# Mamba block: later z projections, and the gate's SiLU deferred into the tile's own scan with separate semaphores for u and z

A Trainium2 kernel in raw Bass, reviewed for correctness before it was run.

## The reference

~~~python
import numpy as np
import jax
import jax.numpy as jnp
def _softmax(x, axis=-1):
    return jax.nn.softmax(x, axis=axis)
def _gelu(x):
    return jax.nn.gelu(x, approximate=True)
def _silu(x):
    return jax.nn.silu(x)
def _sigmoid(x):
    return jax.nn.sigmoid(x)
def _layernorm(x, axis=-1, eps=1e-05):
    m = jnp.mean(x, axis=axis, keepdims=True)
    v = jnp.var(x, axis=axis, keepdims=True)
    return (x - m) / jnp.sqrt(v + eps)
def _scatter_add(tgt, idx, src, axis=0):
    return tgt.at[idx].add(src)
def _segment_sum(src, seg, n):
    return jax.ops.segment_sum(src, seg, n)
kernel_name = 'mk_seq_postln_d1_jaxref_r4_fc0ddc'
def setup_inputs(seed: int=0):
    np.random.seed(seed)
    _w = jnp.asarray
    def _L0_attn_setup():
        import jax, jax.numpy as jnp
        import numpy as np
        D_MODEL, D_STATE, D_CONV, D_INNER = (256, 16, 4, 512)
        BATCH, SEQ = (2, 512)
        key = jax.random.key(seed)
        ks = jax.random.split(key, 12)
        s = 0.02
        inp = {'x': jax.random.normal(ks[0], (BATCH, SEQ, D_MODEL), jnp.float32), 'W_in': jax.random.normal(ks[1], (D_MODEL, 2 * D_INNER), jnp.float32) * s, 'b_in': jnp.zeros((2 * D_INNER,), jnp.float32), 'conv_w': jax.random.normal(ks[2], (D_INNER, 1, D_CONV), jnp.float32) * s, 'conv_b': jnp.zeros((D_INNER,), jnp.float32), 'W_x': jax.random.normal(ks[3], (D_INNER, 2 * D_STATE), jnp.float32) * s, 'b_x': jnp.zeros((2 * D_STATE,), jnp.float32), 'W_dt': jax.random.normal(ks[4], (D_INNER, D_INNER), jnp.float32) * s, 'b_dt': jnp.zeros((D_INNER,), jnp.float32), 'A_log': jnp.log(jnp.tile(jnp.arange(1, D_STATE + 1, dtype=jnp.float32), (D_INNER, 1))), 'D': jnp.ones((D_INNER,), jnp.float32), 'W_out': jax.random.normal(ks[5], (D_INNER, D_MODEL), jnp.float32) * s, 'b_out': jnp.zeros((D_MODEL,), jnp.float32)}
        return inp
    _L0_attn_in = _L0_attn_setup()
    def _L0_ffn_setup():
        import jax, jax.numpy as jnp
        import numpy as np
        D_IN, D_HID = (256, 1024)
        def _ternary(key, shape):
            return jax.random.randint(key, shape, -1, 2).astype(jnp.float32)
        def _tlin(x, w, s):
            return jnp.einsum('bsi,oi->bso', x, w) * s
        key = jax.random.key(seed)
        ks = jax.random.split(key, 12)
        inv = lambda fan: 1.0 / np.sqrt(fan).astype(np.float32)
        return {'x': jax.random.normal(ks[0], (4, 512, D_IN), dtype=jnp.float32), 'w1_w': _ternary(ks[1], (D_HID, D_IN)), 'w1_s': jax.random.uniform(ks[2], (D_HID,), dtype=jnp.float32) * inv(D_IN), 'w2_w': _ternary(ks[3], (D_HID, D_IN)), 'w2_s': jax.random.uniform(ks[4], (D_HID,), dtype=jnp.float32) * inv(D_IN), 'h1_w': _ternary(ks[5], (D_HID, D_HID)), 'h1_s': jax.random.uniform(ks[6], (D_HID,), dtype=jnp.float32) * inv(D_HID), 'h2_w': _ternary(ks[7], (D_HID, D_HID)), 'h2_s': jax.random.uniform(ks[8], (D_HID,), dtype=jnp.float32) * inv(D_HID), 'w3_w': _ternary(ks[9], (D_IN, D_HID)), 'w3_s': jax.random.uniform(ks[10], (D_IN,), dtype=jnp.float32) * inv(D_HID)}
    _L0_ffn_in = _L0_ffn_setup()
    _d = {'L0_attn_x': _L0_attn_in['x'], 'L0_attn_W_in': _L0_attn_in['W_in'], 'L0_attn_b_in': _L0_attn_in['b_in'], 'L0_attn_conv_w': _L0_attn_in['conv_w'], 'L0_attn_conv_b': _L0_attn_in['conv_b'], 'L0_attn_W_x': _L0_attn_in['W_x'], 'L0_attn_b_x': _L0_attn_in['b_x'], 'L0_attn_W_dt': _L0_attn_in['W_dt'], 'L0_attn_b_dt': _L0_attn_in['b_dt'], 'L0_attn_A_log': _L0_attn_in['A_log'], 'L0_attn_D': _L0_attn_in['D'], 'L0_attn_W_out': _L0_attn_in['W_out'], 'L0_attn_b_out': _L0_attn_in['b_out'], 'L0_ffn_w1_w': _L0_ffn_in['w1_w'], 'L0_ffn_w1_s': _L0_ffn_in['w1_s'], 'L0_ffn_w2_w': _L0_ffn_in['w2_w'], 'L0_ffn_w2_s': _L0_ffn_in['w2_s'], 'L0_ffn_h1_w': _L0_ffn_in['h1_w'], 'L0_ffn_h1_s': _L0_ffn_in['h1_s'], 'L0_ffn_h2_w': _L0_ffn_in['h2_w'], 'L0_ffn_h2_s': _L0_ffn_in['h2_s'], 'L0_ffn_w3_w': _L0_ffn_in['w3_w'], 'L0_ffn_w3_s': _L0_ffn_in['w3_s']}
    _x0 = _d['L0_attn_x']
    _d['L0_attn_x'] = jax.random.normal(jax.random.fold_in(jax.random.key(seed), 1), (2, 4096, 256), dtype=_x0.dtype)
    del _x0
    return _d
def reference(L0_attn_x, L0_attn_W_in, L0_attn_b_in, L0_attn_conv_w, L0_attn_conv_b, L0_attn_W_x, L0_attn_b_x, L0_attn_W_dt, L0_attn_b_dt, L0_attn_A_log, L0_attn_D, L0_attn_W_out, L0_attn_b_out, L0_ffn_w1_w, L0_ffn_w1_s, L0_ffn_w2_w, L0_ffn_w2_s, L0_ffn_h1_w, L0_ffn_h1_s, L0_ffn_h2_w, L0_ffn_h2_s, L0_ffn_w3_w, L0_ffn_w3_s):
    def _L0_attn_ref(x, W_in, b_in, conv_w, conv_b, W_x, b_x, W_dt, b_dt, A_log, D, W_out, b_out):
        import jax, jax.numpy as jnp
        import numpy as np
        D_MODEL, D_STATE, D_CONV, D_INNER = (256, 16, 4, 512)
        BATCH, SEQ = (2, 512)
        d_inner, d_state = A_log.shape
        d_conv = conv_w.shape[-1]
        bsz, seq_len, _ = x.shape
        xz = x @ W_in + b_in
        xh, z = jnp.split(xz, 2, axis=-1)
        xc = jnp.transpose(xh, (0, 2, 1))
        xc = jax.lax.conv_general_dilated(xc, conv_w, window_strides=(1,), padding=[(d_conv - 1, 0)], dimension_numbers=('NCH', 'OIH', 'NCH'), feature_group_count=d_inner)
        xc = xc + conv_b[None, :, None]
        xh = jax.nn.silu(jnp.transpose(xc, (0, 2, 1)))
        A = -jnp.exp(A_log)
        x_dbl = xh @ W_x + b_x
        Bmat = x_dbl[..., d_state:]
        delta = jax.nn.softplus(xh @ W_dt + b_dt)
        def step(h, inp):
            d_t, b_t, u_t = inp
            dA = jnp.exp(d_t[:, :, None] * A)
            dBu = d_t[:, :, None] * b_t[:, None, :] * u_t[:, :, None]
            h = dA * h + dBu
            return (h, h.sum(-1))
        h0 = jnp.zeros((bsz, d_inner, d_state), x.dtype)
        _, ys = jax.lax.scan(step, h0, (jnp.swapaxes(delta, 0, 1), jnp.swapaxes(Bmat, 0, 1), jnp.swapaxes(xh, 0, 1)))
        y = jnp.swapaxes(ys, 0, 1) + xh * D
        y = y * jax.nn.silu(z)
        return y @ W_out + b_out
    def _L0_ffn_ref(x, w1_w, w1_s, w2_w, w2_s, h1_w, h1_s, h2_w, h2_s, w3_w, w3_s):
        import jax, jax.numpy as jnp
        import numpy as np
        D_IN, D_HID = (256, 1024)
        def _ternary(key, shape):
            return jax.random.randint(key, shape, -1, 2).astype(jnp.float32)
        def _tlin(x, w, s):
            return jnp.einsum('bsi,oi->bso', x, w) * s
        h = jax.nn.silu(_tlin(x, w1_w, w1_s)) * _tlin(x, w2_w, w2_s)
        h = jax.nn.gelu(_tlin(h, h1_w, h1_s), approximate=False)
        h = jax.nn.gelu(_tlin(h, h2_w, h2_s), approximate=False)
        return _tlin(h, w3_w, w3_s)
    x = L0_attn_x
    x = _layernorm(x + _L0_attn_ref(x, L0_attn_W_in, L0_attn_b_in, L0_attn_conv_w, L0_attn_conv_b, L0_attn_W_x, L0_attn_b_x, L0_attn_W_dt, L0_attn_b_dt, L0_attn_A_log, L0_attn_D, L0_attn_W_out, L0_attn_b_out), axis=-1)
    x = _layernorm(x + _L0_ffn_ref(x, L0_ffn_w1_w, L0_ffn_w1_s, L0_ffn_w2_w, L0_ffn_w2_s, L0_ffn_h1_w, L0_ffn_h1_s, L0_ffn_h2_w, L0_ffn_h2_s, L0_ffn_w3_w, L0_ffn_w3_s), axis=-1)
    return x
_drawn_inputs = setup_inputs
def setup_inputs(seed=0):
    import zlib
    import numpy as np
    out = dict(_drawn_inputs(seed))
    spreads = {'L0_attn_b_in': (0.0, 0.8),
     'L0_attn_conv_b': (0.0, 0.8),
     'L0_attn_b_x': (0.0, 0.8),
     'L0_attn_b_dt': (0.0, 0.8),
     'L0_attn_D': (1.0, 0.6),
     'L0_attn_b_out': (0.0, 0.8)}
    factors = {'L0_attn_W_in': 8.0,
     'L0_attn_conv_w': 8.0,
     'L0_attn_W_x': 8.0,
     'L0_attn_W_dt': 8.0,
     'L0_attn_A_log': 8.0,
     'L0_attn_W_out': 8.0,
     'L0_ffn_w1_w': 8.0,
     'L0_ffn_w1_s': 8.0,
     'L0_ffn_w2_w': 8.0,
     'L0_ffn_w2_s': 8.0,
     'L0_ffn_h1_w': 8.0,
     'L0_ffn_h1_s': 8.0,
     'L0_ffn_h2_w': 8.0,
     'L0_ffn_h2_s': 8.0,
     'L0_ffn_w3_w': 8.0,
     'L0_ffn_w3_s': 8.0}
    for name, (base, spread) in spreads.items():
        noise = np.random.default_rng([zlib.crc32(name.encode()), seed]).standard_normal(out[name].shape)
        drawn = base * np.exp(spread * noise) if base else spread * noise
        out[name] = jnp.asarray(drawn.astype(out[name].dtype))
    for name, factor in factors.items():
        out[name] = (out[name] * factor).astype(out[name].dtype)
    return out
~~~

## The kernel before

This version passed the check below.

Parts that the change does not touch are left out, as marked.

~~~python
from contextlib import ExitStack
import concourse.bass as bass
from concourse import mybir
F32 = mybir.dt.float32
F32R = mybir.dt.float32r
ALU = mybir.AluOpType
ACT = mybir.ActivationFunctionType
P = 128
T = 512
TB = T // P
LN_EPS = 1e-5
EXP_LN = "natural_log_exp_and_others"
def mamba_block(nc, w, x, x1, b_scratch):
    NBATCH, SEQ, DM = x.shape
    DI, NS = w["A_log"].shape
    NTAP = w["conv_w"].shape[2]
    G = DI // P
    KM = DM // P
    Q = 4
    NQ = NS // Q
    STEPS = NQ * G
    S = SEQ // T
    NPROJ = 2 * G
    NFRONT = KM + NPROJ + 1 + G
    FB = 3
    DVE_HALVES = (1, 2, 4, 5, 6, 8, 11, 13)
    POOL_HALVES = ()
    HALVES = tuple(sorted(DVE_HALVES + POOL_HALVES))
    PROJ_STEPS = (1, 2, 5, 6)
    TAP_STEP = 3
    CONV_STEP = 4
    SILU_STEP = 8
    B_STEP = 9
    DT_STEP = 11
    Y_GROUPS = 2
    OUT_STEPS = (3, 4)
    RES_STEPS = (4, 5)
    NORM_STEP = 7
    ROOT_STEP = 8
    SCALE_STEP = 9
    X_STEP = 10
    assert NBATCH == 2 and NFRONT % FB == 0 and STEPS == 16 and len(HALVES) % 2 == 0 and NPROJ == 2 * len(PROJ_STEPS)
    ctx = ExitStack()
    with ctx:
        def sb(name, shape, dt=F32):
            return ctx.enter_context(nc.sbuf_tensor(name, shape, dt))
        def sem(name):
            return ctx.enter_context(nc.semaphore(name))
        w_in = sb("w_in", [P, KM, 2 * DI])
        w_dt = sb("w_dt", [P, G, DI])
        w_b = sb("w_b", [P, G, NS])
        w_out = sb("w_out", [P, G, DM])
        b_in = sb("b_in", [P, NPROJ])
        conv_w = sb("conv_w", [P, G, NTAP])
        conv_b = sb("conv_b", [P, G])
        b_dt = sb("b_dt", [P, G])
        d_skip = sb("d_skip", [P, G])
        b_b = sb("b_b", [NS, 1])
        b_out = sb("b_out", [P, DM])
        a_log = sb("a_log", [P, G, NS])
        a_neg = sb("a_neg", [P, G, NS])
        ident = sb("ident", [P, P])
        x_tok = sb("x_tok", [P, 2, TB, DM])
        xT = sb("xT", [P, KM, T])
        xh_pad = sb("xh_pad", [P, G, NTAP - 1 + T])
        carry = sb("carry", [P, 2, G, NTAP - 1])
        u = sb("u", [P, 2, G, T])
        zs = sb("zs", [P, 2, G, T])
        dt_raw = sb("dt_raw", [P, T])
        dt_exp = sb("dt_exp", [P, T])
        dt_ln = sb("dt_ln", [P, T])
        dt_tmp = sb("dt_tmp", [P, T])
        delta = sb("delta", [P, 2, G, T])
        du = sb("du", [P, 2, G, T])
        b_rows = xT[0:NS, 0, :]
        b_all = sb("b_all", [P, NS, T])
        decay = sb("decay", [P, 2, Q, T])
        drive = sb("drive", [P, 2, Q, T])
        h = sb("h", [P, 2, Q, T])
        pairs = sb("pairs", [P, 2, Q // 2, T])
        state = sb("state", [P, 2, G, NS])
        r = sb("r", [P, TB, DM])
        stats = sb("stats", [P, TB, 6])
        mv = sb("mv", [P, TB, 2])
        rs = sb("rs", [P, 4, TB])
        ysum = [ctx.enter_context(nc.psum_tensor(f"ysum{g}", [P, T], F32)) for g in range(G)]
        front = [ctx.enter_context(nc.psum_tensor(f"front{i}", [P, T], F32)) for i in range(FB)]
        attn = ctx.enter_context(nc.psum_tensor("attn", [P, 2, DM], F32))
        weights_in = sem("weights_in")
        ident_zero = sem("ident_zero")
        ident_ready = sem("ident_ready")
        a_ready = sem("a_ready")
        a_exp = sem("a_exp")
        x_loaded = [sem(f"x_loaded{b}") for b in range(2)]
        front_full = sem("front_full")
        front_evac = sem("front_evac")
        first_tap = sem("first_tap")
        conv_done = sem("conv_done")
        carried = sem("carried")
        gates = sem("gates")
        act_chain = sem("act_chain")
        dve_chain = sem("dve_chain")
        delta_done = sem("delta_done")
        du_done = sem("du_done")
        b_stored = sem("b_stored")
        b_loaded = [sem(f"b_loaded{q}") for q in range(NQ)]
        decay_done = sem("decay_done")
        drive_done = sem("drive_done")
        scanned = sem("scanned")
        saved = sem("saved")
        h_summed = sem("h_summed")
        dve_halved = sem("dve_halved")
        pool_halved = sem("pool_halved")
        y_done = sem("y_done")
        y_evac = sem("y_evac")
        attn_full = sem("attn_full")
        x_used = sem("x_used")
        residual = sem("residual")
        rs_ln = sem("rs_ln")
        var_ready = sem("var_ready")
        x1_ready = sem("x1_ready")
        x1_stored = sem("x1_stored")
        sp_passed = sem("sp_passed")
        dve_passed = sem("dve_passed")
        SOFT = 4
        block = ctx.enter_context(nc.Block())
        weight_loads = [
            (w_in[:], w["W_in"].rearrange("(k p) n -> p k n", p=P)),
            (w_dt[:], w["W_dt"].rearrange("(k p) n -> p k n", p=P)),
            (w_b[:], w["W_x"].rearrange("(k p) n -> p k n", p=P)[:, :, NS:2 * NS]),
            (w_out[:], w["W_out"].rearrange("(k p) n -> p k n", p=P)),
            (b_in[:], w["b_in"].rearrange("(k p) -> p k", p=P)),
            (conv_w[:], w["conv_w"].rearrange("(k p) o t -> p k (o t)", p=P)),
            (conv_b[:], w["conv_b"].rearrange("(k p) -> p k", p=P)),
# ... lines 135 to 140 left out
        WEIGHTS = 16 * len(weight_loads)
# ... lines 142 to 149 left out
        def is_first(s, b):
            return isinstance(s, int) and s == 0 and b == 0
        def wait_halved(eng, n, i):
            steps, halved = (DVE_HALVES, dve_halved) if i in DVE_HALVES else (POOL_HALVES, pool_halved)
# ... lines 154 to 158 left out
        def halve(eng, i):
            slot = HALVES.index(i) % 2
            return eng.tensor_tensor(pairs[:, slot], h[:, i % 2, 0:Q // 2, :], h[:, i % 2, Q // 2:Q, :], ALU.add)
        def is_last(s, b):
            return isinstance(s, int) and s == S - 1 and b == 1
        def wait(eng, semaphore, value):
            if not (isinstance(value, int) and value <= 0):
                eng.wait_ge(semaphore, value)
        @block.sync
        def _(sp):
# ... lines 169 to 173 left out
            def move_b(n, between=lambda: None):
                for q in range(NQ):
                    wait(sp, b_loaded[q], 16 * n)
                wait(sp, front_evac, NFRONT * n + KM + NPROJ + 1)
                sp.dma_start(b_scratch, b_rows).then_inc(b_stored, 16)
                wait(sp, b_stored, 16 * n + 16)
# ... lines 180 to 195 left out
            def tile(s, b):
                n = 2 * s + b
                if not is_first(s, b):
                    store_x1(s if b == 1 else s - 1, 1 - b, n - 1)
                if is_last(s, b):
                    return
                def next_x():
                    if not (isinstance(s, int) and s == S - 1):
                        wait(sp, x_used, n + 1)
                        sp.sem_inc(sp_passed, 1)
# ... lines 206 to 210 left out
        @block.gpsimd
        def _(pool):
            nc.gpsimd.memset(ident[:], 0.0).then_inc(ident_zero, 1)
            pool.wait_ge(ident_zero, 1)
            nc.gpsimd.affine_select(out=ident[:], in_=ident[:], compare_op=ALU.not_equal, fill=1.0,
                                    base=0, pattern=[[-1, P]], channel_multiplier=1).then_inc(ident_ready, 1)
            def tile(s, b):
                n = 2 * s + b
                for q in range(NQ):
                    pool.wait_ge(b_loaded[q], 16 * n + 16)
                    for g in range(G):
                        i = q * G + g
                        if q == 0:
                            pool.wait_ge(du_done, G * n + g + 1)
                        for k in range(0, Q, 2):
                            wait(pool, scanned, Q * (STEPS * n + i - 2) + k + 2)
                            nc.gpsimd.tensor_tensor(
                                drive[:, i % 2, k:k + 2], b_all[:, q * Q + k:q * Q + k + 2, :],
                                du[:, b, g:g + 1, :].broadcast_to([P, 2, T]), ALU.mult
                            ).then_inc(drive_done, 1)
            for_tiles(pool, tile)
        @block.scalar
        def _(act):
            act.wait_ge(weights_in, WEIGHTS)
            act.preload_act_table_set(EXP_LN)
            nc.scalar.activation(a_neg[:], a_log[:], ACT.Exp).then_inc(a_exp, 1)
            def evacuate(n, i, dst, bias=None):
                act.wait_ge(front_full, NFRONT * n + i + 1)
                rows = dst.shape[0]
                if bias is None:
                    nc.scalar.copy(dst, front[i % FB][:rows, :]).then_inc(front_evac, 1)
                else:
                    nc.scalar.activation(dst, front[i % FB][:rows, :], ACT.Identity, bias=bias
                                         ).then_inc(front_evac, 1)
            def front_part(n, b, i, half):
                if i == 0:
                    wait(act, b_stored, 16 * n)
                    evacuate(n, half, xT[:, half, :])
                elif i in PROJ_STEPS:
                    first = 2 * PROJ_STEPS.index(i)
                    if first == G:
                        wait(act, attn_full, 2 * (n - 1))
                    j = first + half
                    if j < G:
                        if j == 0:
                            wait(act, conv_done, G * n)
                        evacuate(n, KM + j, xh_pad[:, j, NTAP - 1:], b_in[:, j:j + 1])
                    else:
                        evacuate(n, KM + j, zs[:, b, j - G, :], b_in[:, j:j + 1])
                elif i in (TAP_STEP, TAP_STEP + 1):
                    g = 2 * (i - TAP_STEP) + half
                    act.wait_ge(front_evac, NFRONT * n + KM + g + 1)
                    act.wait_ge(carried, 2 * n + 2)
                    wait(act, y_done, G * (n - 1))
                    nc.scalar.activation(u[:, b, g, :], xh_pad[:, g, 0:T], ACT.Identity,
                                         bias=conv_b[:, g:g + 1], scale=conv_w[:, g, 0:1]
                                         ).then_inc(first_tap, 1)
                elif i == SILU_STEP and half == 1:
                    act.wait_ge(front_evac, NFRONT * n + KM + NPROJ)
                    nc.scalar.activation(zs[:, b], zs[:, b], ACT.Silu).then_inc(gates, 1)
                    act.wait_ge(conv_done, G * n + G)
                    nc.scalar.activation(u[:, b], u[:, b], ACT.Silu).then_inc(gates, 1)
                    act.preload_act_table_set(EXP_LN)
                elif i == B_STEP and half == 1:
                    evacuate(n, KM + NPROJ, b_rows, b_b[:])
                elif DT_STEP <= i < DT_STEP + G and half == 1:
                    g = i - DT_STEP
                    wait(act, delta_done, G * n + g)
                    evacuate(n, KM + NPROJ + 1 + g, dt_raw[:], b_dt[:, g:g + 1])
                    act.wait_ge(front_evac, NFRONT * n + KM + NPROJ + 2 + g)
                    link = SOFT * (G * n + g)
                    nc.scalar.activation(dt_ln[:], dt_raw[:], ACT.Abs).then_inc(act_chain, 1)
                    act.wait_ge(act_chain, link + 1)
                    nc.scalar.activation(dt_exp[:], dt_ln[:], ACT.Exp, scale=-1.0).then_inc(act_chain, 1)
                    act.wait_ge(act_chain, link + 2)
                    nc.scalar.activation(dt_tmp[:], dt_exp[:], ACT.Identity, bias=1.0).then_inc(act_chain, 1)
                    nc.scalar.activation(dt_ln[:], dt_exp[:], ACT.Ln, bias=1.0).then_inc(act_chain, 1)
            for i in range(STEPS):
                for half in range(2):
                    front_part(0, 0, i, half)
            def tail_part(n, i):
                if i == ROOT_STEP:
                    act.wait_ge(var_ready, n + 1)
                    nc.scalar.activation(rs[:, 1], rs[:, 0], ACT.Ln).then_inc(rs_ln, 1)
                    act.wait_ge(rs_ln, 2 * n + 1)
                    nc.scalar.activation(rs[:, 2], rs[:, 1], ACT.Exp, scale=-0.5).then_inc(rs_ln, 1)
            def tile(s, b):
                n = 2 * s + b
                for q in range(NQ):
                    for g in range(G):
                        i = q * G + g
                        if q == 0:
                            act.wait_ge(delta_done, G * n + g + 1)
                        wait(act, scanned, Q * (STEPS * n + i - 1))
                        if is_first(s, b) and i == 0:
                            act.wait_ge(a_ready, 1)
                        for k in range(Q):
                            st = q * Q + k
                            nc.scalar.activation(decay[:, i % 2, k], delta[:, b, g, :], ACT.Exp,
                                                 scale=a_neg[:, g, st:st + 1]).then_inc(decay_done, 1)
                            if k % 2 == 1 and i >= 1 and not is_last(s, b):
                                front_part(n + 1, 1 - b, i - 1, k // 2)
                        if not is_first(s, b):
                            tail_part(n - 1, i)
                if not is_last(s, b):
                    for half in range(2):
                        front_part(n + 1, 1 - b, STEPS - 1, half)
            for_tiles(act, tile)
            tail_part(2 * S - 1, ROOT_STEP)
        @block.tensor
        def _(pe):
            def free_bank(n, i):
                wait(pe, front_evac, NFRONT * n + i - FB + 1)
            def front_part(n, b, i, s_next):
                if i == 0:
                    pe.wait_ge(x_loaded[b], 16 * s_next + 16)
                    for k in range(KM):
                        free_bank(n, k)
                        for c in range(TB):
                            mm = nc.tensor.transpose(front[k % FB][:, c * P:(c + 1) * P],
                                                     x_tok[:, b, c, k * P:(k + 1) * P], ident[:])
                        mm.then_inc(front_full, 1)
                elif i in PROJ_STEPS:
                    if i == 1:
                        pe.wait_ge(front_evac, NFRONT * n + KM)
                    first = 2 * PROJ_STEPS.index(i)
                    for j in range(first, first + 2):
                        free_bank(n, KM + j)
                        for k in range(KM):
                            mm = nc.tensor.matmul(front[(KM + j) % FB][:], w_in[:, k, j * P:(j + 1) * P],
                                                  xT[:, k, :], start=(k == 0), stop=(k == KM - 1))
                        mm.then_inc(front_full, 1)
                elif i == B_STEP:
                    pe.wait_ge(gates, 2 * n + 2)
                    m = KM + NPROJ
                    free_bank(n, m)
                    for k in range(G):
                        mm = nc.tensor.matmul(front[m % FB][:NS, :], w_b[:, k, :], u[:, b, k, :],
                                              start=(k == 0), stop=(k == G - 1))
                    mm.then_inc(front_full, 1)
                elif DT_STEP <= i < DT_STEP + G:
                    g = i - DT_STEP
                    m = KM + NPROJ + 1 + g
                    free_bank(n, m)
                    for k in range(G):
                        mm = nc.tensor.matmul(front[m % FB][:], w_dt[:, k, g * P:(g + 1) * P], u[:, b, k, :],
                                              start=(k == 0), stop=(k == G - 1))
                    mm.then_inc(front_full, 1)
            def tail_part(n, b, i):
                if i in OUT_STEPS:
                    half = OUT_STEPS.index(i)
                    pe.wait_ge(y_done, G * n + G)
                    wait(pe, residual, 2 * n + half)
                    for c in range(2):
                        tb = 2 * half + c
                        for k in range(G):
                            mm = nc.tensor.matmul(attn[:, c, :], zs[:, b, k, tb * P:(tb + 1) * P], w_out[:, k, :],
                                                  start=(k == 0), stop=(k == G - 1))
                    mm.then_inc(attn_full, 1)
            pe.wait_ge(weights_in, WEIGHTS)
            pe.wait_ge(ident_ready, 1)
            for i in range(STEPS):
                front_part(0, 0, i, 0)
            def tile(s, b):
                n = 2 * s + b
                for q in range(NQ):
                    for g in range(G):
                        i = q * G + g
                        if not is_last(s, b):
                            front_part(n + 1, 1 - b, i, s + b)
                        if i in HALVES:
                            wait_halved(pe, n, i)
                            states = [pairs[:, HALVES.index(i) % 2, k, :] for k in range(Q // 2)]
                        else:
                            pe.wait_ge(scanned, Q * (STEPS * n + i + 1))
                            states = [h[:, i % 2, k, :] for k in range(Q)]
                        if q == 0:
                            wait(pe, y_evac, G * (n - 1) + g + 1)
                        for k, hk in enumerate(states):
                            mm = nc.tensor.matmul(ysum[g][:], ident[:], hk, start=(q == 0 and k == 0),
                                                  stop=(q == NQ - 1 and k == len(states) - 1))
                        mm.then_inc(h_summed, 1)
                        if not is_first(s, b):
                            tail_part(n - 1, 1 - b, i)
            for_tiles(pe, tile)
            for i in OUT_STEPS:
                tail_part(2 * S - 1, 1, i)
        @block.vector
        def _(dve):
# ... lines 400 to 408 left out
                    nc.vector.tensor_copy(xh_pad[:, :, 0:NTAP - 1], carry[:, b]).then_inc(carried, 1)
                if CONV_STEP <= i < CONV_STEP + G:
                    g = i - CONV_STEP
                    dve.wait_ge(first_tap, G * n + g + 1)
                    for t in range(1, NTAP):
                        if t > 1:
                            chain[0] += 1
                            dve.wait_ge(dve_chain, chain[0])
                        last = nc.vector.scalar_tensor_tensor(
                            u[:, b, g, :], xh_pad[:, g, t:t + T], conv_w[:, g, t:t + 1], u[:, b, g, :],
                            ALU.mult, ALU.add)
                        last.then_inc(conv_done if t == NTAP - 1 else dve_chain, 1)
                    if g == G - 1:
                        nc.vector.tensor_copy(carry[:, b], xh_pad[:, :, T:T + NTAP - 1]).then_inc(carried, 1)
                if DT_STEP + 1 <= i < DT_STEP + 1 + G:
                    g = i - DT_STEP - 1
                    dve.wait_ge(act_chain, SOFT * (G * n + g) + SOFT)
                    nc.vector.scalar_tensor_tensor(dt_exp[:], dt_tmp[:], -1.0, dt_exp[:],
                                                   ALU.add, ALU.subtract).then_inc(dve_chain, 1)
                    nc.vector.scalar_tensor_tensor(dt_ln[:], dt_raw[:], 0.0, dt_ln[:],
                                                   ALU.max, ALU.add).then_inc(dve_chain, 1)
                    chain[0] += 2
                    dve.wait_ge(dve_chain, chain[0])
                    nc.vector.tensor_tensor(delta[:, b, g, :], dt_ln[:], dt_exp[:], ALU.subtract
                                            ).then_inc(delta_done, 1)
                    dve.wait_ge(delta_done, G * n + g + 1)
                    nc.vector.tensor_tensor(du[:, b, g, :], delta[:, b, g, :], u[:, b, g, :], ALU.mult
                                            ).then_inc(du_done, 1)
            def tail_part(n, b, i, chain):
                for g in range(Y_GROUPS * i, min(Y_GROUPS * (i + 1), G)):
                    dve.wait_ge(h_summed, STEPS * n + STEPS)
                    nc.vector.scalar_tensor_tensor(u[:, b, g, :], u[:, b, g, :], d_skip[:, g:g + 1], ysum[g][:],
                                                   ALU.mult, ALU.add).then_inc(y_evac, 1)
                    dve.wait_ge(y_evac, G * n + g + 1)
                    nc.vector.tensor_tensor(zs[:, b, g, :], u[:, b, g, :], zs[:, b, g, :], ALU.mult).then_inc(y_done, 1)
                if i in RES_STEPS:
                    half = RES_STEPS.index(i)
                    dve.wait_ge(attn_full, 2 * n + half + 1)
                    dve.wait_ge(x_used, n + 1)
                    part = r[:, 2 * half:2 * half + 2, :]
                    nc.vector.tensor_tensor(part, attn[:], part, ALU.add).then_inc(residual, 1)
                if i == NORM_STEP:
                    dve.wait_ge(residual, 2 * n + 2)
                    for c in range(TB):
                        nc.vector.bn_stats(stats[:, c], r[:, c]).then_inc(dve_chain, 1)
                    chain[0] += TB
                    dve.wait_ge(dve_chain, chain[0])
                    dve.sem_inc(dve_passed, 1)
                    for c in range(TB):
                        nc.vector.bn_aggr(mv[:, c], stats[:, c]).then_inc(dve_chain, 1)
                    chain[0] += TB
                    dve.wait_ge(dve_chain, chain[0])
                    nc.vector.tensor_scalar(rs[:, 0], mv[:, :, 1], LN_EPS, None, ALU.add).then_inc(var_ready, 1)
                if i == SCALE_STEP:
                    dve.wait_ge(rs_ln, 2 * n + 2)
                    nc.vector.tensor_tensor(rs[:, 1], rs[:, 2], rs[:, 2], ALU.mult).then_inc(dve_chain, 1)
                    chain[0] += 1
                    dve.wait_ge(dve_chain, chain[0])
                    nc.vector.tensor_tensor(rs[:, 1], rs[:, 1], rs[:, 0], ALU.mult).then_inc(dve_chain, 1)
                    chain[0] += 1
                    dve.wait_ge(dve_chain, chain[0])
                    nc.vector.tensor_scalar(rs[:, 1], rs[:, 1], -0.5, 1.5, ALU.mult, ALU.add).then_inc(dve_chain, 1)
                    chain[0] += 1
                    dve.wait_ge(dve_chain, chain[0])
                    nc.vector.tensor_tensor(rs[:, 3], rs[:, 1], rs[:, 2], ALU.mult).then_inc(dve_chain, 1)
                    chain[0] += 1
                    dve.wait_ge(dve_chain, chain[0])
                    for c in range(TB):
                        nc.vector.tensor_scalar(r[:, c], r[:, c], mv[:, c, 0:1], rs[:, 3, c:c + 1],
                                                ALU.subtract, ALU.mult).then_inc(x1_ready, 1)
            FRONT_LINKS = G * (NTAP - 2) + 2 * G
            TAIL_LINKS = 2 * TB + 4
# ... lines 481 to 484 left out
            def tile(s, b):
# ... lines 486 to 488 left out
                for q in range(NQ):
                    for g in range(G):
# ... lines 491 to 494 left out
                        else:
                            wait(dve, h_summed, STEPS * m + before + 1)
                        if q == 0 and g == 0:
                            dve.wait_ge(saved, 1 + STEPS * (n - 1) if not is_first(s, b) else 1)
                        for k in range(Q):
                            st = q * Q + k
# ... lines 501 to 509 left out
                        if i in DVE_HALVES:
                            wait_pair_slot(dve, n, i)
                            halve(nc.vector, i).then_inc(dve_halved, 1)
                        if not is_first(s, b):
                            tail_part(n - 1, 1 - b, i, chain)
                        if not is_last(s, b):
                            front_part(n + 1, 1 - b, i, chain)
                        if i == X_STEP:
# ... lines 518 to 525 left out
def ffn_block(nc, w, x1, out):
    NBATCH, SEQ, DM = x1.shape
    H = w["h1_w"].shape[0]
    KM = DM // P
    KH = H // P
    S = SEQ // T
    NT = NBATCH * S
    SET = 4
    STAGES = 6
    RAW = 4
    HALF = KH // 2
    OUT = HALF + 4
    NSETS = OUT + 1
    assert NSETS % 2 == 1 and HALF == SET and TB == 4 and KM == 2
    shapes = (("w1_w", KM, H), ("w2_w", KM, H), ("h1_w", KH, H), ("h2_w", KH, H), ("w3_w", KH, DM))
    pieces = [(name, o, kb) for name, kb, n_out in shapes for o in range(n_out // P)]
    TURNS = sum((kb + SET - 1) // SET for _, _, kb in pieces)
    ctx = ExitStack()
    with ctx:
        def sb(name, shape, dt=F32, stack=ctx):
            return stack.enter_context(nc.sbuf_tensor(name, shape, dt))
        def sem(name):
            return ctx.enter_context(nc.semaphore(name))
# ... lines 549 to 578 left out
        bank = [ctx.enter_context(nc.psum_tensor(f"bank{i}", [P, T], F32)) for i in range(2 * SET)]
# ... lines 580 to 617 left out
        def wait(eng, semaphore, value):
            if not (isinstance(value, int) and value <= 0):
                eng.wait_ge(semaphore, value)
        def for_tiles(eng, body):
# ... lines 622 to 626 left out
            for b in range(2):
                body(S - 1, b)
        def is_last(s, b):
            return isinstance(s, int) and s == S - 1 and b == 1
        def banks(i, b):
            h = (i + b) % 2
# ... lines 633 to 680 left out
        def _(sp):
# ... lines 682 to 687 left out
            def program(m, q, parts):
# ... lines 689 to 691 left out
                def tile(s, b):
# ... lines 693 to 695 left out
                    sp.dma_start(out[b, bass.ds(s * T, T), :].rearrange("(c p) d -> p c d", p=P), r[:]
                                 ).then_inc(q.y_stored, 16)
                    if not (isinstance(s, int) and s == S - 1):
                        load_x(s + 1, b)
                load_x(0, 0)
# ... lines 701 to 711 left out
        def _(pe):
            pe.wait_ge(ident_ready, 1)
            pe_weights(split, sems_split)
            pe.wait_ge(ones_ready, 1)
            pe.wait_ge(counted, 1)
            nc.tensor.matmul(bank[0][0:1, 0:1], differ_all[:], ones[:], start=True, stop=True
                             ).then_inc(count_full, 1)
            def program(m, q, parts):
                GATE_SETS = range(HALF)
                def free_set(n, i):
                    before, tile = (i - 2, n) if i >= 2 else (i - 2 + NSETS, n - 1)
                    if before in GATE_SETS:
                        wait(pe, q.dve_evac, (HALF + 1) * tile + before + 1)
                    elif before == OUT:
                        wait(pe, q.dve_evac, (HALF + 1) * tile + HALF + 1)
                    else:
                        wait(pe, q.act_evac, 4 * tile + before - HALF + 1)
                def product(dst, lhs, rhs, k, last_k):
                    for v in range(parts):
                        mm = nc.tensor.matmul(dst, lhs(v), rhs(v), start=(k == 0 and v == 0),
                                              stop=(k == last_k and v == parts - 1))
                    return mm
                def turn_x(b, s, target):
                    pe.wait_ge(q.x_loaded[b], 16 * s + 16)
                    for k in range(KM):
                        for c in range(TB):
# ... lines 738 to 740 left out
                if parts == 1:
                    pe.wait_ge(q.kept, TURNS)
                turn_x(0, 0, banks(OUT, 1)[2:4])
                def tile(s, b):
                    n = 2 * s + b
                    pe.wait_ge(q.xT_ready, KM * n + KM)
                    for i in range(HALF):
                        free_set(n, i)
# ... lines 749 to 755 left out
                    for layer, (name, src) in enumerate((("h1_w", "a"), ("h2_w", "b"))):
                        for half in range(2):
                            i = HALF + 2 * layer + half
                            free_set(n, i)
                            for k in range(KH):
                                if half == 0:
                                    block_ready(n, layer, k)
                                for j in range(SET):
                                    o = half * SET + j
                                    mm = product(banks(i, b)[j][:],
                                                 lambda v: m[name][:, k, o * P:(o + 1) * P],
                                                 lambda v: m[src][:, v, k, :], k, KH - 1)
                            mm.then_inc(q.set_full, 1)
                    free_set(n, OUT)
                    if not is_last(s, b):
                        turn_x(1 - b, s + b, banks(OUT, b)[2:4])
                    for k in range(KH):
                        block_ready(n, 2, k)
                        for c in range(TB):
                            for v in range(parts):
                                mm = nc.tensor.matmul(
                                    banks(OUT, b)[c // 2][:, (c % 2) * DM:(c % 2 + 1) * DM],
                                    m["a"][:, v, k, c * P:(c + 1) * P], m["w3_w"][:, k, :],
                                    start=(k == 0 and v == 0 and c % 2 == 0),
                                    stop=(k == KH - 1 and v == parts - 1), skip_group_check=True)
                    mm.then_inc(q.set_full, 1)
                def block_ready(n, layer, k):
                    if parts == 2:
                        pe.wait_ge(q.high, 3 * KH * n + KH * layer + k + 1)
                        pe.wait_ge(q.low, 3 * KH * n + KH * layer + k + 1)
                    elif layer == 0:
                        pe.wait_ge(q.gated, KH * n + k + 1)
                    else:
                        pe.wait_ge(q.raw, 2 * KH * n + KH * (layer - 1) + k + 1)
                for_tiles(pe, tile)
            by_mode(pe, program)
        @block.scalar
        def _(act):
            act_weights(split, sems_split)
            act.wait_ge(scales_in, 16 * 5)
            def program(m, q, parts):
                def tile(s, b):
# ... lines 798 to 801 left out
                    for i in range(HALF):
                        act.wait_ge(q.set_full, NSETS * n + i + 1)
                        for j in range(2):
                            o = 2 * i + j
                            wait(act, q.gated, KH * n + o - 1)
                            nc.scalar.activation(gate[:, j], banks(i, b)[2 * j][:], ACT.Silu,
                                                 scale=s1[:, o:o + 1]).then_inc(q.gate_ready, 1)
                        if parts == 2 and i > 0:
                            for j in range(2):
                                gate_high(2 * i - 2 + j)
# ... lines 812 to 814 left out
                    for layer, (dst, scale) in enumerate((("b", s_h1), ("a", s_h2))):
                        for half in range(2):
                            i = HALF + 2 * layer + half
                            act.wait_ge(q.set_full, NSETS * n + i + 1)
                            for j in range(SET):
                                o = half * SET + j
                                src = banks(i, b)[j][:]
                                if parts == 1:
# ... lines 823 to 830 left out
                            if parts == 2:
                                act.wait_ge(q.high, 3 * KH * n + KH * (layer + 1) + half * SET + SET)
                            act.wait_ge(q.raw, 2 * KH * n + KH * layer + half * SET + SET)
                            act.sem_inc(q.act_evac, 1)
                    act.wait_ge(q.var_ready, n + 1)
# ... lines 836 to 839 left out
        def _(dve):
# ... lines 841 to 854 left out
            def program(m, q, parts):
                LINKS = 2 * TB + 1
# ... lines 857 to 872 left out
                def tile(s, b):
# ... lines 874 to 877 left out
                    for i in range(HALF):
# ... lines 879 to 888 left out
                        dve.sem_inc(q.dve_evac, 1)
                        if parts == 2 and i > 0:
                            for j in range(2):
                                gate_low(2 * i - 2 + j)
                    if parts == 2:
                        for o in range(KH - 2, KH):
                            gate_low(o)
                        for layer, dst in ((1, "b"), (2, "a")):
                            for o in range(KH):
                                if layer == 2 and o == SET and not is_last(s, b):
                                    x_parts(n + 1, banks(OUT, b)[2:4])
                                dve.wait_ge(q.raw, 2 * KH * n + KH * (layer - 1) + o + 1)
                                dve.wait_ge(q.high, 3 * KH * n + KH * layer + o + 1)
                                low(n, layer, o, m[dst])
                    elif not is_last(s, b):
                        x_parts(n + 1, banks(OUT, b)[2:4])
                    link = LINKS * n
# ... lines 906 to 912 left out
                    dve.wait_ge(q.o_scaled, TB // 2 * n + TB // 2)
                    if not is_last(s, b):
                        dve.wait_ge(q.xT_ready, KM * n + 2 * KM)
                    dve.sem_inc(q.dve_evac, 1)
# ... lines 917 to 936 left out
def build(nc, ins, out):
    x = ins["L0_attn_x"]
    NBATCH, SEQ, DM = x.shape
    NS = ins["L0_attn_A_log"].shape[1]
    x1 = nc.dram_tensor("x1_scratch", (NBATCH, SEQ, DM), F32).ap()
    b_scratch = nc.dram_tensor("b_scratch", (NS, T), F32).ap()
    mamba_block(nc, {k[len("L0_attn_"):]: v for k, v in ins.items() if "attn" in k}, x, x1, b_scratch)
    ffn_block(nc, {k[len("L0_ffn_"):]: v for k, v in ins.items() if "ffn" in k}, x1, out)
_OUT = ((2, 4096, 256), "float32")
def kernel(**inputs):
# ... lines 947 to 952 left out
    for name in inputs:
        a = _np.ascontiguousarray(inputs[name])
        arrays[f"in_{name}"] = a
        ins[name] = nc.dram_tensor(f"in_{name}", a.shape, _mybir.dt.from_np(a.dtype), kind="ExternalInput").ap()
    out = nc.dram_tensor("out_0", _OUT[0], _mybir.dt.from_np(_np.dtype(_OUT[1])), kind="ExternalOutput").ap()
# ... lines 958 to 961 left out
~~~

## The change

The change spreads the front work of the next tile more evenly over the sixteen scan steps. The four z projections move from steps 5 and 6 to steps 7 and 8. The SiLU of `zs` leaves the front and runs one tile later, next to the SiLU of the following tile's `u`, since only the tail reads it; the last tile gates its own `zs` during its scan. The single `gates` semaphore becomes `u_gated`, which releases the B and dt matmuls, and `z_gated`, which releases the product in the tail.

~~~diff
--- before.py
+++ after.py
@@ -25,9 +25,9 @@
     FB = 3
     DVE_HALVES = (1, 2, 4, 5, 6, 8, 11, 13)
     POOL_HALVES = ()
     HALVES = tuple(sorted(DVE_HALVES + POOL_HALVES))
-    PROJ_STEPS = (1, 2, 5, 6)
+    PROJ_STEPS = (1, 2, 7, 8)
     TAP_STEP = 3
     CONV_STEP = 4
     SILU_STEP = 8
     B_STEP = 9
@@ -96,9 +96,10 @@
         front_evac = sem("front_evac")
         first_tap = sem("first_tap")
         conv_done = sem("conv_done")
         carried = sem("carried")
-        gates = sem("gates")
+        u_gated = sem("u_gated")
+        z_gated = sem("z_gated")
         act_chain = sem("act_chain")
         dve_chain = sem("dve_chain")
         delta_done = sem("delta_done")
         du_done = sem("du_done")
@@ -241,8 +242,11 @@
                     nc.scalar.copy(dst, front[i % FB][:rows, :]).then_inc(front_evac, 1)
                 else:
                     nc.scalar.activation(dst, front[i % FB][:rows, :], ACT.Identity, bias=bias
                                          ).then_inc(front_evac, 1)
+            def gate_z(n, b):
+                act.wait_ge(front_evac, NFRONT * n + KM + NPROJ)
+                nc.scalar.activation(zs[:, b], zs[:, b], ACT.Silu).then_inc(z_gated, 1)
             def front_part(n, b, i, half):
                 if i == 0:
                     wait(act, b_stored, 16 * n)
                     evacuate(n, half, xT[:, half, :])
@@ -264,13 +268,13 @@
                     wait(act, y_done, G * (n - 1))
                     nc.scalar.activation(u[:, b, g, :], xh_pad[:, g, 0:T], ACT.Identity,
                                          bias=conv_b[:, g:g + 1], scale=conv_w[:, g, 0:1]
                                          ).then_inc(first_tap, 1)
-                elif i == SILU_STEP and half == 1:
-                    act.wait_ge(front_evac, NFRONT * n + KM + NPROJ)
-                    nc.scalar.activation(zs[:, b], zs[:, b], ACT.Silu).then_inc(gates, 1)
+                if i == SILU_STEP and half == 1:
                     act.wait_ge(conv_done, G * n + G)
-                    nc.scalar.activation(u[:, b], u[:, b], ACT.Silu).then_inc(gates, 1)
+                    nc.scalar.activation(u[:, b], u[:, b], ACT.Silu).then_inc(u_gated, 1)
+                    if not (isinstance(n, int) and n == 0):
+                        gate_z(n - 1, 1 - b)
                     act.preload_act_table_set(EXP_LN)
                 elif i == B_STEP and half == 1:
                     evacuate(n, KM + NPROJ, b_rows, b_b[:])
                 elif DT_STEP <= i < DT_STEP + G and half == 1:
@@ -309,8 +313,11 @@
                             nc.scalar.activation(decay[:, i % 2, k], delta[:, b, g, :], ACT.Exp,
                                                  scale=a_neg[:, g, st:st + 1]).then_inc(decay_done, 1)
                             if k % 2 == 1 and i >= 1 and not is_last(s, b):
                                 front_part(n + 1, 1 - b, i - 1, k // 2)
+                        if is_last(s, b) and i == SILU_STEP + 1:
+                            gate_z(n, b)
+                            act.preload_act_table_set(EXP_LN)
                         if not is_first(s, b):
                             tail_part(n - 1, i)
                 if not is_last(s, b):
                     for half in range(2):
@@ -340,9 +347,9 @@
                             mm = nc.tensor.matmul(front[(KM + j) % FB][:], w_in[:, k, j * P:(j + 1) * P],
                                                   xT[:, k, :], start=(k == 0), stop=(k == KM - 1))
                         mm.then_inc(front_full, 1)
                 elif i == B_STEP:
-                    pe.wait_ge(gates, 2 * n + 2)
+                    pe.wait_ge(u_gated, n + 1)
                     m = KM + NPROJ
                     free_bank(n, m)
                     for k in range(G):
                         mm = nc.tensor.matmul(front[m % FB][:NS, :], w_b[:, k, :], u[:, b, k, :],
@@ -439,8 +446,9 @@
                     dve.wait_ge(h_summed, STEPS * n + STEPS)
                     nc.vector.scalar_tensor_tensor(u[:, b, g, :], u[:, b, g, :], d_skip[:, g:g + 1], ysum[g][:],
                                                    ALU.mult, ALU.add).then_inc(y_evac, 1)
                     dve.wait_ge(y_evac, G * n + g + 1)
+                    dve.wait_ge(z_gated, n + 1)
                     nc.vector.tensor_tensor(zs[:, b, g, :], u[:, b, g, :], zs[:, b, g, :], ALU.mult).then_inc(y_done, 1)
                 if i in RES_STEPS:
                     half = RES_STEPS.index(i)
                     dve.wait_ge(attn_full, 2 * n + half + 1)
~~~

## The check

The check is the build for the chip, then a run in the instruction-level simulator with its race detector on. The run must end, and the outputs must be finite and agree with the reference within bounds. The ways it can end:

A. it passes
B. a data race: two accesses to the same memory (SBUF, PSUM or DRAM) that nothing orders, a PSUM bank conflict among them
C. a semaphore race: a wait that different increments can meet, or an increment or clear that is not ordered with a wait and can change what the wait sees
D. deadlock or hang: instructions wait on each other for ever, whether the build finds the cycle, the simulator stops, or the run times out
E. NaN or inf turns up in an output or on the way
F. wrong values: finite, but they differ from the reference by more than the check allows
G. a read of memory that was never written or still holds another tile's data, or an access out of bounds
H. the build refuses the kernel: no space, an operand or instruction that the hardware rules do not allow, or a check of the builder such as low-precision accumulation
I. the chip stops the program with an error

## The review, before the run

**`zs`, the buffer whose timing moved.** ACT writes raw z in front n, ACT gates it in place, DVE multiplies it in the tail, and PE reads it for `attn`.
- Evacuation to gating: `gate_z` waits `front_evac >= NFRONT * n + KM + NPROJ`, which is exactly the last z evacuation of tile n.
- Gating to DVE: `dve.wait_ge(z_gated, n + 1)` stands before the product. DVE to PE is still `y_done`.
- Reuse: front n+1 fills the other half, `zs[:, 1-b]`, last read by the output matmuls of tile n-1. The `first == G` wait fires at step 7 (`PROJ_STEPS.index(7)` is 2) and asks `attn_full >= 2n`, which covers both halves of tile n-1.
- Halves: inside `tile(s, b)` the call is `front_part(n + 1, 1 - b, ...)`, so `gate_z(n - 1, 1 - b)` resolves to tile n, half b.

**Count of `z_gated`.** Front 0 skips the gate. Fronts 1 to 2S-1 gate tiles 0 to 2S-2. The last tile gates itself at `i == SILU_STEP + 1`. That gives 2S increments, all from ACT in order. The tail of tile n needs n+1, issued during scan n at step 9, while the tail runs in scan n+1 or after the loop. The next increment comes after ACT has waited on `scanned` from the following scan, so it is ordered after the DVE waits.

**Count of `u_gated`.** One increment per front; PE waits n+1 with its own n. The path from u's SiLU to DVE's `du` still runs through PE, `front_full`, ACT and `act_chain`.

**Branch structure on ACT.** Step 8 is now both a projection step and `SILU_STEP`. The former `elif` became `if`, so half 1 evacuates index 9 and then gates. `B_STEP` and the dt steps hang from the second chain and match nothing in the first.

**`xT` and its alias `b_rows`.** Projections now read `xT` at step 8, one step before ACT overwrites `xT[0:NS, 0, :]`. That evacuation waits `front_full >= 15n + 11`, signalled by the B matmul, which PE issues after projections 6 and 7. Safe.

**PSUM banks.** NFRONT = 15 and FB = 3. The index order is still 0,1 | 2,3 | 4,5 | 6,7 | 8,9 | 10 | 11 to 14, in the same order on PE and ACT. Index 9 reuses bank 0 and waits `front_evac >= 15n + 7`, the evacuation of index 6.

**Deadlock, the place that deserves the least trust.**
- PE at step 8 needs index 6 evacuated. ACT does this at scan step 8 after k=1, needing only `scanned` through step 6 and PE's step 7 matmul.
- ACT at step 9 needs indices 8 and 9 from PE step 8, `scanned` through step 7, and `conv_done` from DVE step 7. The latter needs first taps that ACT issued by scan step 5.
- PE at step 9 needs `u_gated` from ACT step 9. DVE may be held for `h_summed` of step 9 only at step 11. No edge points back.
- In the prologue, PE step 7 needs evacuations through index 4 and the `attn_full` wait is skipped as non-positive. DVE steps 4 to 7 feed `conv_done`. It runs through.
- The last tile's gate waits only on an old `front_evac` value.

**Activation tables.** Both SiLU sites end with `act.preload_act_table_set(EXP_LN)`, so the following `Exp` and `Ln` run as before.

**Numerics, shapes and resources.** The operations and operands are identical; only their time changes. There is one more semaphore, about forty in this block, under the 256 on the core, of which some are reserved. No shown use of `gates` survives. A use in the omitted lines is the only build risk, and the old tail needed none.

Chances: A 91%, B 2%, C 1%, D 3%, E 0.5%, F 1%, G 0.5%, H 1%, I 0%.

Forecast: A

## The result

The version passed the check.

## An earlier try

An earlier version of this change deadlocked:

~~~text
DeadlockException: Deadlock detected!
simulate(): machine quiescent with 23 timeline(s) still parked — deadlock:
  core 0 I-1048: parked on SemWait { wait: SyncWait { sync_type: semaphore, id: 107, ant_name: Some("front_full"), wait_mode: sem_ge_imm, wait_value: Some(11), wait_reg: None }, receive_overhead_ns: 8 }
  core 0 I-1050: parked on DeviceAcquire { device: Engine { engine: Activation, component: WAIT_STAGE }, role: OTHER, parts: DeviceParts { mask: 65535, mode: 0 } }
  core 0 I-1052: parked on DeviceAcquire { device: Engine { engine: Activation, component: WAIT_STAGE }, role: OTHER, parts: DeviceParts { mask: 65535, mode: 0 } }
  core 0 I-1054: parked on DeviceAcquire { device: Engine { engine: Activation, component: WAIT_STAGE }, role: OTHER, parts: DeviceParts { mask: 65535, mode: 0 } }
  core 0 I-1056: parked on DeviceAcquire { device: Engine { engine: Activation, component: WAIT_STAGE }, role: OTHER, parts: DeviceParts { mask: 65535, mode: 0 } }
  core 0 I-1057: parked on DeviceAcquire { device: Engine { engine: Activation, component: WAIT_STAGE }, role: OTHER, parts: DeviceParts { mask: 65535, mode: 0 } }
[cut]
~~~

From that version to this one:

~~~diff
--- before.py
+++ after.py
@@ -263,19 +263,19 @@
                         evacuate(n, KM + j, zs[:, b, j - G, :], b_in[:, j:j + 1])
                 elif i in (TAP_STEP, TAP_STEP + 1):
                     g = 2 * (i - TAP_STEP) + half
                     act.wait_ge(front_evac, NFRONT * n + KM + g + 1)
                     act.wait_ge(carried, 2 * n + 2)
                     wait(act, y_done, G * (n - 1))
                     nc.scalar.activation(u[:, b, g, :], xh_pad[:, g, 0:T], ACT.Identity,
                                          bias=conv_b[:, g:g + 1], scale=conv_w[:, g, 0:1]
                                          ).then_inc(first_tap, 1)
-                elif i == SILU_STEP and half == 1:
+                if i == SILU_STEP and half == 1:
                     act.wait_ge(conv_done, G * n + G)
                     nc.scalar.activation(u[:, b], u[:, b], ACT.Silu).then_inc(u_gated, 1)
                     if not (isinstance(n, int) and n == 0):
                         gate_z(n - 1, 1 - b)
                     act.preload_act_table_set(EXP_LN)
                 elif i == B_STEP and half == 1:
                     evacuate(n, KM + NPROJ, b_rows, b_b[:])
                 elif DT_STEP <= i < DT_STEP + G and half == 1:
                     g = i - DT_STEP
~~~

## Why

With KM = 2, NPROJ = 8, G = 4 and NFRONT = 15, the riskiest point is ACT at step 8. There `PROJ_STEPS = (1, 2, 7, 8)` meets `SILU_STEP = 8`, so one call must take two branches.

**Two chains on ACT.** `if i == SILU_STEP and half == 1:` begins a second chain. At step 8, half 1, ACT evacuates front index 9 in the first chain and then gates `u` in the second. Steps 9 and 11 to 14 match nothing in the first chain, so the B and dt branches are unaffected. PE needs no split, since its B branch tests 9.

**The earlier try decides this point.** The printed difference is that one line, with `elif` where `if` now stands. Step 8 then always took `elif i in PROJ_STEPS:`, and the `u` SiLU with its `.then_inc(u_gated, 1)` was never issued.

In the prologue, PE issues the projections of step 8, which bring `front_full` to 10. At step 9 it waits in `pe.wait_ge(u_gated, n + 1)` for 1, before the B matmul and its `front_full` increment. ACT evacuates indices 8 and 9 and then waits in `evacuate(n, KM + NPROJ, b_rows, b_b[:])` for 0 + 10 + 1 = 11. The tool shows exactly this: `front_full` with `wait_value: Some(11)`. ACT waits for PE, and PE waits for an increment that no instruction makes. The PE park itself is not among the printed lines; it follows from the code.

**Count of `z_gated`.** SEQ = 4096 and T = 512 give S = 8 and 16 tiles. Fronts 1 to 15 gate tiles 0 to 14, and `if is_last(s, b) and i == SILU_STEP + 1:` gates tile 15. The tail's largest wait in `dve.wait_ge(z_gated, n + 1)` is 16. Without the last-tile call, the final tail would wait for 16 with 15 made; not run.

**Halves of `zs`.** Front n writes `zs[:, b]` and gates `zs[:, 1 - b]`, the half of tile n-1. Passing `b` instead would gate tile n's z, under a wait that covers tile n-1's evacuations, and would leave tile 0's z ungated; not run. Before refilling its half, front n waits `attn_full` for 2(n-1), which covers the output matmuls of tile n-2, the last readers. PE issues those at steps 3 and 4 of scan n-1, the scan that also runs front n, before the new projection steps 7 and 8.

**Raw and gated z.** `act.wait_ge(front_evac, NFRONT * n + KM + NPROJ)` puts the gate after the evacuation of index 9, and the `z_gated` wait puts the tail's product after the gate. An indirect order may also exist: the tail waits for the sums of all sixteen steps, and ACT issues the decays of the later steps after the gate. Whether the race detector would accept that alone is not run.

**Banks and `xT`.** Index 9 reuses bank 0 and waits for 15n + 7, the evacuation of index 6. The write to `b_rows`, an alias of `xT`, waits for the B matmul's increment, 15n + 11. PE issues that matmul after the last projection that reads `xT`.

**Not settled.** The pass shows that the whole holds together; it does not show which single waits are needed. The tile loop and the head of the DVE program are partly left out above.

## On a chip

The pass leaves open whether the table switches around the moved SiLU calls are right on a chip: the Trainium skill's page "ScalarE: Activation LUTs" says a function missing from the active table set gives a wrong, smooth result with no fault, and that a back-end pass normally prevents this by placing a load. Whether the new schedule is faster rests on nothing shown.

## The review in hindsight

The forecast was right. The step that decided it is under "Branch structure on ACT": "Step 8 is now both a projection step and `SILU_STEP`. The former `elif` became `if`, so half 1 evacuates index 9 and then gates." The earlier try differs in that one line and deadlocked, so the review had checked the place that separates the two versions.

The `z_gated` count, with its separate case for the last tile, also stands: 15 front gates plus one make the 16 that the final tail waits for.

The review put its least trust in a cycle of waits among PE, ACT and DVE. The deadlock of the earlier try was of another kind, an increment that was never issued. The review had closed that case already, so this is a matter of emphasis and not an error.

## What to carry to other kernels

When a step number moves in a schedule built from `if`/`elif` on step constants, check each engine's chain for two constants that are now equal. An `elif` behind an equal test drops its work and its semaphore increments, and an engine that waits for them can hang. When work is deferred by one tile, count its increments over all tiles against the largest wait, with the first and last tile as separate cases.
